# A change to a kernel

A Trainium2 kernel in raw Bass. Each change is traced through the code before it is run; then its result is given, and at the end why.

## The inputs

From the reference program:

~~~python
kernel_name = 'mk_decoder_preln_d1_seqx_r4_a886c4'
~~~

The reference program's inputs, by name, type and shape:

~~~text
x: float32 [4, 1024, 256]
ctx_1024: float32 [4, 77, 256]
L0_attn_WQ: float32 [256, 256]
L0_attn_WK: float32 [256, 256]
L0_attn_WO: float32 [256, 256]
L0_attn_Winv: float32 [256, 256]
L0_attn_U_b: float32 [256, 64]
L0_attn_V_b: float32 [256, 64]
L0_attn_W_b: float32 [256, 64]
L0_attn_bias_b: float32 [256]
L0_attn_U_t: float32 [256, 64]
L0_attn_V_t: float32 [256, 64]
L0_attn_W_t: float32 [256, 64]
L0_attn_X_t: float32 [256, 64]
L0_attn_bias_t: float32 [256]
L0_attn_alpha_bi: float32 []
L0_attn_alpha_tri: float32 []
L0_xattn_q_w: float32 [256, 256]
L0_xattn_k_w: float32 [256, 256]
L0_xattn_norm_w: float32 [256]
L0_xattn_gate_w: float32 [256, 256]
L0_xattn_gate_b: float32 [256]
L0_ffn_w_gate: float32 [704, 256]
L0_ffn_w_up: float32 [704, 256]
L0_ffn_w_down: float32 [256, 704]
~~~

## The kernel

This version passes the check below. Parts that the changes do not touch are left out, as marked.

~~~python
from contextlib import ExitStack
import concourse.bass as bass
from concourse import mybir
F32 = mybir.dt.float32
F32R = mybir.dt.float32r
BF16 = mybir.dt.bfloat16
I32 = mybir.dt.int32
ALU = mybir.AluOpType
ACT = mybir.ActivationFunctionType
AX = mybir.AxisListType
P = 128
LN_EPS = 1e-5
RMS_EPS = 1e-6
QBLOCK = 16
# ... lines 15 to 20 left out
START = 1
def decoder_layer(nc, x, ctx_in, WQ, WK, WO, Winv, U_b, V_b, W_b, bias_b, U_t, V_t, W_t, X_t, bias_t,
                  alpha_bi, alpha_tri, q_w, k_w, norm_w, gate_w, gate_b, w_gate, w_up, w_down, out):
    B, S, D = x.shape
    C = ctx_in.shape[1]
    R = U_b.shape[1]
    I = w_gate.shape[0]
    KD = D // P
    TPB = S // P
    NT = B * TPB
    HALF = TPB // 2
    HTOK = HALF * P
    KI = -(-I // P)
    ILAST = I - (KI - 1) * P
    CH = I // 2
    XB = D // QBLOCK
    HB = I // QBLOCK
    CTX0 = P - C
    SCALE = float(D) ** -0.5
    assert D == 2 * P and HTOK == 512 and R == 64 and CH <= 512 and C <= P and CH % QBLOCK == 0
# ... lines 41 to 47 stand in the diff
        def sem(name):
            return ctx.enter_context(nc.semaphore(name))
        ident = sb("ident", [P, P])
        ident16 = sb("ident16", [P, P], BF16)
        causal = sb("causal", [P, P], BF16)
        ones = sb("ones", [P, 1])
        tok = sb("tok", [P, TPB], I32)
        inv_count = sb("inv_count", [P, TPB])
# ... lines 56 to 78 left out
        att_w = sb("att_w", [P, KD, D])
# ... lines 80 to 85 left out
        xn = sb("xn", [P, HALF, D])
        xnT = sb("xnT", [P, KD, HTOK])
        scanA = sb("scanA", [P, HTOK])
        scanD = sb("scanD", [R, HTOK])
        scanE = sb("scanE", [R, HTOK])
        zE = sb("zE", [R, HTOK])
# ... lines 92 to 97 left out
        nT = sb("nT", [P, KD, S])
        tT = sb("tT", [P, KD, S])
# ... lines 100 to 117 left out
        RPB = RAW // B
        RBLK = RPB // QBLOCK
# ... lines 120 to 123 left out
        assert RAW <= 9 * KD * D and RPB % QBLOCK == 0 and RAW % B == 0
        wm = sb("wm", [P, RPB])
        wsc = sb("wsc", [P, 4, RBLK])
# ... lines 127 to 144 left out
        tri0 = over(xn, 2, HTOK)[0:R, 0, :]
        pos = over(tT, S)[0:R + 1, :].bitcast(I32)
        xs = sb("xs", [P, 4, XB])
        hs = sb("hs", [P, 5, HB])
        ps = ctx.enter_context(nc.psum_tensor("ps", [P, 8, 512], F32))
# ... lines 150 to 159 left out
        s_proj, s_used, s_z, s_tri0, s_tri = (sem(n) for n in ("proj", "proj_used", "zE_ready", "tri0_ready", "tri_ready"))
        s_y, s_x1, s_st2, s_mv2, s_fac, s_fc = (sem(n) for n in ("y_ready", "x1_ready", "st2_s", "mv2_s", "factors", "factor_steps"))
        s_n, s_hid, s_v, s_base, s_t2, s_nT, s_tt, s_tT = (sem(n) for n in ("n_ready", "hid_ready", "V_ready", "base_ready", "t2", "nT_ready", "tt", "tT_ready"))
        s_g, s_gz, s_th = (sem(n) for n in ("gate_ready", "gz_ready", "th_ready"))
        s_S, s_mx, s_nb, s_exp, s_pt, s_pT, s_pv = (sem(n) for n in ("logits", "max_s", "nbias_s", "exp_done", "pt", "pT_ready", "pv"))
        s_ri, s_d, s_e, s_x2, s_st3, s_mv3 = (sem(n) for n in ("ri", "dmix1", "dmix2", "x2_ready", "st3_s", "mv3_s"))
# ... lines 166 to 168 left out
        s_pad, s_wsc, s_wy, s_wm, s_ws, s_wchain = (sem(n) for n in ("pad_cleared", "w_scales", "w_scaled", "w_rounder", "w_sum", "w_chain"))
        s_lo, s_neg, s_xy, s_hy = (sem(n) for n in ("xq_low_ready", "mean3_ready", "xy_ready", "hy_ready"))
        s_wlo = sem("w_low_ready")
        s_wq = sem("weights_quant")
# ... lines 173 to 184 left out
        def _(sp):
# ... lines 186 to 191 left out
            load(2, (wo, rows(WO)), (ub2[:, :, 0:R], rows(U_b)), (ut[:], rows(U_t)),
                 (bb[:], bias_b.rearrange("(j p) -> p j", p=P)), (bt[:], bias_t.rearrange("(j p) -> p j", p=P)),
                 (alphas[:, 0:1], alpha_bi.broadcast_to([P, 1])), (alphas[:, 1:2], alpha_tri.broadcast_to([P, 1])))
            load(3, (qw, rows(q_w)), (kw, rows(k_w)), (gw, rows(gate_w)),
                 (norm_col[:], norm_w.rearrange("(j p) -> p j", p=P)),
                 (norm_row[:], norm_w.rearrange("(a n) -> a n", a=1).broadcast_to([P, D])),
                 (gate_row[:], gate_b.rearrange("(a n) -> a n", a=1).broadcast_to([P, D])))
# ... lines 199 to 207 left out
            with sp.Fori(0, NT) as n:
                sp.wait_ge(s_y3, START + n + 1)
# ... lines 210 to 212 left out
        def _(pool):
            g = nc.gpsimd
            steps = [0]
            g.sem_inc(s_v, START)
# ... lines 217 to 234 left out
            def rstd_half(q, h):
                c = slice(h * HALF, (h + 1) * HALF)
                pool.wait_ge(s_mv1, q + 1)
                g.tensor_tensor(rstd1[:, c], mv[:, c, 1], powers[:, 0, 0:HALF], ALU.add).then_inc(s_ve1, 1)
                pool.wait_ge(s_ve1, q + 1)
                g.tensor_tensor(rstd1[:, c], rstd1[:, c], powers[:, 2, 0:HALF], ALU.pow).then_inc(s_rs1, 1)
            def z_half(q, h):
                pool.wait_ge(s_used, 5 * q + 4)
                if h or not isinstance(q, int) or q:
                    pool.wait_ge(s_tri, q)
                g.tensor_tensor(zE[:], scanE[:], inv_row[:, h * HTOK:(h + 1) * HTOK],
                                ALU.mult).then_inc(s_z, 1)
            def factors_half(b, h):
                q = b * 2 + h
                c = slice(h * HALF, (h + 1) * HALF)
                pool.wait_ge(s_mv2, q + 1)
                var = mv2[:, c, 1]
                seq = [
                    (sm[:, 0, c], var, powers[:, 0, 0:HALF], ALU.add),
                    (sm[:, 1, c], sm[:, 0, c], powers[:, 2, 0:HALF], ALU.pow),
                    (sm[:, 2, c], sm[:, 1, c], sm[:, 1, c], ALU.mult),
                    (sm[:, 3, c], sm[:, 2, c], var, ALU.mult),
                    (sm[:, 4, c], sm[:, 3, c], powers[:, 1, 0:HALF], ALU.add),
                    (sm[:, 5, c], sm[:, 4, c], powers[:, 2, 0:HALF], ALU.pow),
                    (sm[:, 6, c], sm[:, 4, c], powers[:, 3, 0:HALF], ALU.pow),
                    (sm[:, 7, c], sm[:, 1, c], sm[:, 5, c], ALU.mult),
                ]
                for k, (o, a, w, op) in enumerate(seq):
                    g.tensor_tensor(o, a, w, op).then_inc(s_fc, 1)
                    pool.wait_ge(s_fc, q * len(seq) + (k + 1))
                g.sem_inc(s_fac, 1)
            def values_half(b, h):
                q = b * 2 + h
                pool.wait_ge(s_n, q + 1)
                pool.wait_ge(s_pv, START + b * TPB)
                for i in range(h * HALF, (h + 1) * HALF):
                    last = g.tensor_tensor(V[:, i, :], nrm[:, i % HALF, :], norm_row[:], ALU.mult)
                last.then_inc(s_v, 1)
                pool.wait_ge(s_hid, q + 1)
                for i in range(h * HALF, (h + 1) * HALF):
                    last = g.tensor_tensor(X[:, b * TPB + i, :], X[:, b * TPB + i, :], hid[:, i, :], ALU.add)
                last.then_inc(s_base, 1)
# ... lines 277 to 311 stand in the diff
                batch(b, True)
            batch(B - 1, False)
            pool.wait_ge(s_mv3, NT)
            g.tensor_tensor(rstd3[:, 0, :], mv3[:, :, 1], powers[:, 0, :], ALU.add).then_inc(s_r3, 1)
            pool.wait_ge(s_r3, 1)
            g.tensor_tensor(rstd3[:, 0, :], rstd3[:, 0, :], powers[:, 2, :], ALU.pow).then_inc(s_r3, 1)
            def round_x(m):
                pool.wait_ge(s_xm, m + 1)
# ... lines 320 to 325 left out
                g.tensor_tensor(xq.rearrange("p (b k) -> p b k", k=QBLOCK), xy.rearrange("p (b k) -> p b k", k=QBLOCK),
                                xs[:, 1, :].unsqueeze(2).broadcast_to([P, XB, QBLOCK]), ALU.mult).then_inc(s_xq, 1)
# ... lines 328 to 344 left out
        def _(act):
            a = nc.scalar
            for s_ in (s_exp, s_pT, s_hqT):
                a.sem_inc(s_, START)
            def xnT_half(q, h):
                for j in range(2):
                    act.wait_ge(s_t1, q * 2 + (j + 1))
                    act.wait_ge(s_proj, q * 5)
                    a.activation(xnT[:, :, j * 2 * P:(j + 1) * 2 * P],
                                 ps[:, 6 + j, :].rearrange("p (k n) -> p k n", k=KD), ACT.Copy).then_inc(s_xnT, 1)
# ... lines 355 to 365 stand in the diff
            def exp_tile(b, i):
                n = b * TPB + i
                act.wait_ge(s_nb, n + 1)
                if i >= 2:
                    act.wait_ge(s_pt, b * CPB + chunk0[i - 1])
                L = (i + 2) * P
                a.activation(prob[:, i % 2, CTX0:L], flat[:, CTX0:L], ACT.Exp, bias=nbias[:, i:i + 1],
                             scale=SCALE, accum_out=rsum[:, i:i + 1]).then_inc(s_exp, 1)
            def turn_tile(b, i):
                if i >= 2:
                    act.wait_ge(s_pv, START + b * TPB + (i - 1))
                for c, blocks in enumerate(chunks[i]):
                    k = chunk0[i] + c
                    act.wait_ge(s_pt, b * CPB + (k + 1))
                    bank, m0, m = 3 + k % 2, blocks[0], len(blocks)
                    if m0 == 0:
                        a.activation(probT[0:C, i % 2, 0, :], ps[0:C, bank, 0:P], ACT.Copy)
                        last = a.activation(probT[:, i % 2, 1:m, :], ps[:, bank, P:m * P], ACT.Copy)
                    else:
# ... lines 385 to 407 stand in the diff
            a.activation(gwT[:], ps[:, 2, :].rearrange("p (j n) -> p j n", j=KD), ACT.Copy).then_inc(prep_ev, 1)
            act.wait_ge(prep_mm, 6)
            a.activation(ctxT[:, 0, :], ps[:, 5, 0:B * C], ACT.Copy)
            a.activation(ctxT[:, 1, :], ps[:, 6, 0:B * C], ACT.Copy).then_inc(prep_ev, 1)
            act.wait_ge(prep_mm, 7)
            for m in range(KD):
                last = a.activation(proj_w[:, m, :], ps[:, m, 0:6 * R], ACT.Copy)
            last.then_inc(prep_ev, 1)
            act.wait_ge(prep_mm, 8)
            a.activation(out_w1[:], ps[:, 2, 0:D], ACT.Copy)
            a.activation(out_w2[:], ps[0:R + 1, 3, 0:D], ACT.Copy).then_inc(prep_ev, 1)
            act.wait_ge(prep_mm, 9)
            for m in range(KD):
                last = a.activation(ctx_keys[:, m, :], ps[:, 4 + m, 0:B * C], ACT.Copy)
# ... lines 422 to 427 stand in the diff
            for t in range(2 * KD):
                dst = (wg_h, wu_h)[t // KD]
                act.wait_ge(s_wt, t + 1)
                a.activation(dst[:, t % KD, :].rearrange("p (c n) -> p c n", c=2),
                             ps[:, 2 * (t % 2):2 * (t % 2) + 2, 0:CH], ACT.Copy).then_inc(s_wT, 1)
            act.wait_ge(s_wt, 2 * KD + 3)
            for t in range(2):
                a.activation(wdT[:, 2 * t:2 * t + 2, :], ps[:, 4 + t, :], ACT.Copy)
            a.activation(wdT[:, 4, :], ps[:, 6, 0:D], ACT.Copy)
            a.activation(wdT[0:ILAST, KI - 1, :], ps[0:ILAST, 6, D:2 * D], ACT.Copy).then_inc(s_wT, 1)
# ... lines 438 to 443 left out
            def x_high(m, u):
                act.wait_ge(s_t3, m + 1)
                a.activation(xq_h[:, u, :, :], ps[:, 4, 0:KD * P].rearrange("p (k n) -> p k n", k=KD),
                             ACT.Copy).then_inc(s_xqT, 1)
            def down_turn(n):
                act.wait_ge(s_th2, n + 1)
                act.wait_ge(s_dn, START + n)
                a.activation(hqT[:, 0:4, :], ps[:, 5, :].rearrange("p (k n) -> p k n", n=P), ACT.Copy)
                a.activation(hqT[:, 4, :], ps[:, 6, 0:P], ACT.Copy)
                a.activation(hqT[0:ILAST, 5, :], ps[0:ILAST, 6, P:2 * P], ACT.Copy).then_inc(s_hqT, 1)
# ... lines 454 to 483 left out
        def _(pe):
            mm = nc.tensor.matmul
            turn = nc.tensor.transpose
            for s_ in (s_pv, s_t2, s_dn):
                nc.tensor.sem_inc(s_, START)
            pe.wait_ge(s_const, 1)
            pe.wait_ge(w_in[0], 48)
            for m in range(KD):
                for k in range(KD):
                    last = mm(ps[:, 0, m * P:(m + 1) * P], winv[:, k, m * P:(m + 1) * P], vwb[:, k, :],
# ... lines 494 to 496 left out
            for j in range(KD):
                for i in range(KD):
                    last = turn(ps[:, 1, j * D + i * P:j * D + (i + 1) * P], wo[:, i, j * P:(j + 1) * P], ident[:])
            last.then_inc(prep_mm, 1)
            pe.wait_ge(w_in[3], 16 * 6)
            for j in range(KD):
                for i in range(KD):
                    last = turn(ps[:, 2, j * D + i * P:j * D + (i + 1) * P], gw[:, i, j * P:(j + 1) * P], ident[:])
            last.then_inc(prep_mm, 1)
            for bank, (a_, b_) in ((3, (qw, kw)), (4, (kw, qw))):
                for m in range(KD):
                    for k in range(KD):
                        last = mm(ps[:, bank, m * D:(m + 1) * D], a_[:, k, m * P:(m + 1) * P], b_[:, k, :],
# ... lines 510 to 512 left out
            for k in range(KD):
                for b in range(B):
                    last = turn(ps[:, 5 + k, b * C:(b + 1) * C], ctx_rows[:, b, k * P:(k + 1) * P], ident[0:C, 0:C])
# ... lines 516 to 519 left out
            for m in range(KD):
                c = slice(m * P, (m + 1) * P)
                for dst, w_, r_ in ((0, wk, vwb[:, :, R:2 * R]), (R, wk, inner[:, :, 0:R]), (2 * R, wq, vwb[:, :, 0:R]),
                                    (3 * R, wq, inner[:, :, R:2 * R]), (4 * R, wk, wt[:, :, :]), (5 * R, wq, vt[:, :, :])):
                    for k in range(KD):
                        last = mm(ps[:, m, dst:dst + R], w_[:, k, c], r_[:, k, :], start=(k == 0), stop=(k == KD - 1))
# ... lines 526 to 528 left out
            for k in range(KD):
                mm(ps[:, 2, 0:D], ub2[:, k, :], woT[:, k, :], start=(k == 0), stop=(k == KD - 1))
            for k in range(KD):
                last = mm(ps[0:R + 1, 3, 0:D], ut2[:, k, :], woT[:, k, :], start=(k == 0), stop=(k == KD - 1))
            last.then_inc(prep_mm, 1)
            pe.wait_ge(prep_v, 6)
            pe.wait_ge(prep_ev, 3)
            for m in range(KD):
                for k in range(KD):
# ... lines 538 to 547 stand in the diff
                    for k in range(KD):
                        for t in range(2):
                            last = turn(ps[:, 6 + j, (k * 2 + t) * P:(k * 2 + t + 1) * P],
                                        xn[:, j * 2 + t, k * P:(k + 1) * P], ident[:])
                    last.then_inc(s_t1, 1)
            def proj_half(q, h):
                tiles = [(P, lambda k: proj_w[:, k, 0:2 * R]), (P, lambda k: proj_w[:, k, 2 * R:4 * R]),
                         (R, lambda k: proj_w[:, k, 4 * R:5 * R]), (R, lambda k: xt[:, k, :]),
                         (R, lambda k: proj_w[:, k, 5 * R:6 * R])]
                pe.wait_ge(s_xnT, q * 2 + 2)
                for t, (m, w_) in enumerate(tiles):
                    if t >= 2:
                        pe.wait_ge(s_used, q * 5 + (t - 1))
                    for k in range(KD):
                        last = mm(ps[0:m, 6 + t % 2, :], w_(k), xnT[:, k, :], start=(k == 0), stop=(k == KD - 1))
                    last.then_inc(s_proj, 1)
# ... lines 564 to 572 stand in the diff
                    mm(o, bi[:, c], out_w1[:], start=True, stop=False)
                    mm(o, tri[:, c], out_w2[:], start=False, stop=True).then_inc(s_y, 1)
# ... lines 575 to 595 stand in the diff
                if i >= 2 and i % 2 == 0:
                    pe.wait_ge(s_gz, b * TPB + i)
                for k in range(KD):
                    last = mm(ps[:, 2, (i % 2) * D:(i % 2 + 1) * D], nT[:, k, i * P:(i + 1) * P], gwT[:, k, :],
                              start=(k == 0), stop=(k == KD - 1))
                last.then_inc(s_g, 1)
            def logits_tile(b, i):
                if i == 0:
                    pe.wait_ge(s_tT, b * 4 + 2)
                else:
                    pe.wait_ge(s_exp, START + b * TPB + i)
                if i == HALF:
                    pe.wait_ge(s_tT, b * 4 + 4)
# ... lines 609 to 612 left out
                for k in range(KD):
                    mm(flat[:, CTX0:P], nT[:, k, q], ctx_keys[:, k, bass.ds(b * C, C)] if not isinstance(b, int) else
                       ctx_keys[:, k, b * C:(b + 1) * C], start=(k == 0), stop=(k == KD - 1))
                for lo in [v for v in (P, 512, 1024) if v < L]:
                    hi = min(L, (lo // 512 + 1) * 512)
                    diag = hi == L
                    for k in range(KD):
                        last = mm(flat[:, lo:hi], tT[:, k, q], nT[:, k, lo - P:hi - P], start=(k == 0),
                                  stop=(k == KD - 1 and not diag), skip_group_check=diag)
                    if diag:
                        last = mm(flat[:, L - P:L], ident16[:], causal[:], start=False, stop=True,
                                  skip_group_check=True)
                last.then_inc(s_S, 1)
            def turn_tile(b, i):
                pe.wait_ge(s_exp, START + b * TPB + (i + 1))
                for c, blocks in enumerate(chunks[i]):
                    k = chunk0[i] + c
                    if k >= 2:
                        pe.wait_ge(s_pT, START + b * CPB + (k - 1))
                    for s_, m in enumerate(blocks):
                        if m == 0:
                            last = turn(ps[0:C, 3 + k % 2, 0:P], prob[:, i % 2, CTX0:P], ident[:])
                        else:
                            last = turn(ps[:, 3 + k % 2, s_ * P:(s_ + 1) * P], prob[:, i % 2, m * P:(m + 1) * P], ident[:])
                    last.then_inc(s_pt, 1)
            def pv_tile(b, i):
                if i:
                    pe.wait_ge(s_d, START + b * TPB + i)
                if i % HALF == 0:
                    pe.wait_ge(s_v, START + b * 2 + (i // HALF + 1))
                pe.wait_ge(s_pT, START + b * CPB + chunk0[i + 1])
                crow = ctx_rows[:, b, :]
                mm(ps[:, 5, 0:D], probT[0:C, i % 2, 0, :], crow, start=True, stop=False)
                for m in range(1, i + 2):
# ... lines 647 to 680 stand in the diff
            for t in range(2 * KD):
                src, k = (wg_r, wu_r)[t // KD], t % KD
                pe.wait_ge(s_wq, B)
                if t == 0:
                    pe.wait_ge(s_x2, NT)
                if t >= 2:
                    pe.wait_ge(s_wlo, t - 1)
                b0 = 2 * (t % 2)
                for r in range(KI):
                    rows_ = P if r < KI - 1 else ILAST
                    lo, hi = r * P, r * P + rows_
                    if lo < CH < hi:
                        turn(ps[:, b0, lo:CH], src[0:CH - lo, r, k * P:(k + 1) * P], ident[0:CH - lo, 0:CH - lo])
                        last = turn(ps[:, b0 + 1, 0:hi - CH], src[CH - lo:rows_, r, k * P:(k + 1) * P],
                                    ident[CH - lo:rows_, CH - lo:rows_])
                    else:
                        bk, off = (b0, lo) if hi <= CH else (b0 + 1, lo - CH)
                        last = turn(ps[:, bk, off:off + rows_], src[0:rows_, r, k * P:(k + 1) * P],
                                    ident[0:rows_, 0:rows_])
                last.then_inc(s_wt, 1)
            for t in range(3):
                for v in range(2):
                    kt = 2 * t + v
                    cols = P if kt < KI - 1 else ILAST
                    for r in range(KD):
                        last = turn(ps[0:cols, 4 + t, v * D + r * P:v * D + (r + 1) * P],
                                    wd_r[:, r, kt * P:kt * P + cols], ident[:])
                last.then_inc(s_wt, 1)
            def x_turn(m, first=False):
# ... lines 710 to 712 left out
                for k in range(KD):
                    last = turn(ps[:, 4, k * P:(k + 1) * P], xq[:, k * P:(k + 1) * P], ident[:])
                last.then_inc(s_t3, 1)
            def gate_up(n, u, c, first=False):
# ... lines 717 to 720 left out
                for bank, wh, wl in ((c, wg_h, wg_l), (2 + c, wu_h, wu_l)):
                    for k in range(KD):
                        mm(ps[:, bank, 0:CH], xq_h[:, u, k, :], wh[:, k, cols], start=(k == 0), stop=False)
                        mm(ps[:, bank, 0:CH], xq_h[:, u, k, :], wl[:, k, cols], start=False, stop=False)
                        last = mm(ps[:, bank, 0:CH], xq_l[:, u, k, :], wh[:, k, cols], start=False,
                                  stop=(k == KD - 1))
                last.then_inc(s_gu, 1)
            def h_turn(n, first=False):
                pe.wait_ge(s_hq, n + 1)
                if not first:
                    pe.wait_ge(s_hqT, START + n)
                for k in range(KI):
                    cols = P if k < KI - 1 else ILAST
                    last = turn(ps[0:cols, 5 + k // 4, (k % 4) * P:(k % 4 + 1) * P], hq[:, k * P:k * P + cols], ident[:])
                last.then_inc(s_th2, 1)
            def down(n):
                pe.wait_ge(s_hqT, START + n + 1)
                pe.wait_ge(s_y3, START + n)
                for k in range(KI):
                    rows_ = P if k < KI - 1 else ILAST
                    last = mm(ps[:, 7, 0:D], hqT[0:rows_, k, :], wdT[0:rows_, k, :], start=(k == 0), stop=(k == KI - 1))
# ... lines 742 to 767 left out
        def _(ve):
            v = nc.vector
            for s_ in (s_d, s_y3):
                v.sem_inc(s_, START)
# ... lines 772 to 786 left out
            for m in range(KD):
                last = v.scalar_tensor_tensor(att_w[:, m, :], ps[:, 3, m * D:(m + 1) * D], norm_col[:, m:m + 1],
# ... lines 789 to 802 left out
            def norm1_half(b, q, h):
                wait_apart(x_in, b * 16 + 16)
                c0 = h * HALF
                for i in range(c0, c0 + HALF):
                    last = v.bn_stats(st[:, i, :], X[:, b * TPB + i, :])
                last.then_inc(s_st1, 1)
                wait_apart(s_st1, q + 1)
                for i in range(c0, c0 + HALF):
                    last = v.bn_aggr(mv[:, i, :], st[:, i, :])
                last.then_inc(s_mv1, 1)
# ... lines 813 to 818 stand in the diff
                last.then_inc(s_xn, 1)
            def sums_half(b, q, h):
                c = slice(h * HTOK, (h + 1) * HTOK)
                def scan(o, part, bank, k):
                    ve.wait_ge(s_proj, q * 5 + k)
                    start = o[:, HTOK - 1:HTOK] if h else 0.0
                    v.tensor_tensor_scan(o[:, :], ones[part, :].broadcast_to([part.stop, HTOK]), ps[part, bank, :], start, ALU.mult,
                                         ALU.add).then_inc(s_used, 1)
                scan(scanA[:, :], slice(0, P), 6, 1)
                ve.wait_ge(s_proj, q * 5 + 2)
                ve.wait_ge(s_used, q * 5 + 1)
                ve.wait_ge(s_y, b * TPB)
                v.tensor_tensor(bi[:, c], scanA[:], ps[:, 7, :], ALU.mult).then_inc(s_used, 1)
                scan(scanD[:, :], slice(0, R), 6, 3)
                if h or not isinstance(q, int) or q:
                    ve.wait_ge(s_z, q)
                scan(scanE[:, :], slice(0, R), 7, 4)
                ve.wait_ge(s_proj, q * 5 + 5)
                v.tensor_tensor(tri0, scanD[:], ps[0:R, 6, :], ALU.mult).then_inc(s_used, 1)
            def tri_half(q, h):
                c = slice(h * HTOK, (h + 1) * HTOK)
                ve.wait_ge(s_used, q * 5 + 5)
                ve.wait_ge(s_z, q + 1)
                v.tensor_tensor(tri[0:R, c], tri0, zE[:], ALU.mult).then_inc(s_tri, 1)
            def x1_half(b, h):
                q = b * 2 + h
                for i in range(h * HALF, (h + 1) * HALF):
                    n = b * TPB + i
                    ve.wait_ge(s_y, b * TPB + (i // 2 * 2 + 2))
                    v.scalar_tensor_tensor(X[:, n, :], ps[:, 6 + i % HALF // 2, (i % 2) * D:(i % 2 + 1) * D], inv_count[:, i:i + 1], X[:, n, :],
                                           ALU.mult, ALU.add).then_inc(s_x1, 1)
                    if i > h * HALF:
                        wait_apart(s_x1, n)
                        v.bn_stats(st2[:, i % HALF - 1, :], X[:, n - 1, :])
                wait_apart(s_x1, b * TPB + (h + 1) * HALF)
                v.bn_stats(st2[:, HALF - 1, :], X[:, b * TPB + ((h + 1) * HALF - 1), :]).then_inc(s_st2, 1)
                wait_apart(s_st2, q + 1)
                for i in range(h * HALF, (h + 1) * HALF):
                    last = v.bn_aggr(mv2[:, i, :], st2[:, i % HALF, :])
                last.then_inc(s_mv2, 1)
            def norm2_half(b, h):
                q = b * 2 + h
                ve.wait_ge(s_fac, q + 1)
                ve.wait_ge(s_t2, START + q * 2)
                ve.wait_ge(s_v, START + q)
                for i in range(h * HALF, (h + 1) * HALF):
                    last = v.tensor_scalar(nrm[:, i % HALF, :], X[:, b * TPB + i, :], mv2[:, i, 0:1], sm[:, 7, i:i + 1],
                                           ALU.subtract, ALU.mult)
                last.then_inc(s_n, 1)
                for i in range(h * HALF, (h + 1) * HALF):
                    last = v.tensor_scalar(hid[:, i, :], X[:, b * TPB + i, :], mv2[:, i, 0:1], sm[:, 1, i:i + 1],
                                           ALU.subtract, ALU.mult)
                last.then_inc(s_hid, 1)
# ... lines 872 to 883 left out
            def mix_tile(b, i):
                n = b * TPB + i
                ve.wait_ge(s_exp, START + n + 1)
                v.reciprocal(rinv[:, i:i + 1], rsum[:, i:i + 1]).then_inc(s_ri, 1)
                ve.wait_ge(s_ri, n + 1)
                ve.wait_ge(s_pv, START + n + 1)
                v.scalar_tensor_tensor(dmix[:, 0, :], ps[:, 5, 0:D], rinv[:, i:i + 1], hid[:, i, :], ALU.mult,
                                       ALU.subtract).then_inc(s_d, 1)
                ve.wait_ge(s_d, START + n + 1)
                ve.wait_ge(s_th, n + 1)
                v.scalar_tensor_tensor(dmix[:, 1, :], th[:, i, :], 1.0, dmix[:, 0, :], ALU.add,
                                       ALU.mult).then_inc(s_e, 1)
                ve.wait_ge(s_e, n + 1)
                ve.wait_ge(s_base, b * 2 + (i // HALF + 1))
                v.scalar_tensor_tensor(X[:, n, :], dmix[:, 1, :], 0.5, X[:, n, :], ALU.mult, ALU.add).then_inc(s_x2, 1)
                wait_apart(s_x2, n + 1)
                v.bn_stats(st3[:], X[:, n, :]).then_inc(s_st3, 1)
                wait_apart(s_st3, n + 1)
                v.bn_aggr(mv3_tile[:], st3[:]).then_inc(s_ag3, 1)
                ve.wait_ge(s_ag3, n + 1)
                v.tensor_copy(mv3[:, n, :], mv3_tile[:]).then_inc(s_mv3, 1)
            def raw_scales(b):
                part = raw[:, bass.ds(b * RPB, RPB)] if not isinstance(b, int) else raw[:, b * RPB:(b + 1) * RPB]
                ve.wait_ge(w_in[5], 16 * 5)
                v.tensor_reduce(wsc[:, 0, :], part.rearrange("p (b k) -> p b k", k=QBLOCK), AX.X, ALU.max,
                                apply_absolute_value=True).then_inc(s_wchain, 1)
                ve.wait_ge(s_wchain, b * 3 + 1)
                v.tensor_scalar(wsc[:, 1, :], wsc[:, 0, :], 1.0 / FP4_TOP, SCALE_FLOOR, ALU.mult, ALU.max)
                v.tensor_scalar(wsc[:, 2, :], wsc[:, 0, :], TIE_DOWN / FP4_TOP, SCALE_FLOOR, ALU.mult,
                                ALU.max).then_inc(s_wchain, 1)
                ve.wait_ge(s_wchain, b * 3 + 2)
                v.reciprocal(wsc[:, 3, :], wsc[:, 2, :]).then_inc(s_wsc, 1)
            def raw_rounder(b):
                part = raw[:, bass.ds(b * RPB, RPB)] if not isinstance(b, int) else raw[:, b * RPB:(b + 1) * RPB]
                ve.wait_ge(s_wy, b + 1)
                v.tensor_scalar(wm[:].bitcast(I32), part.bitcast(I32), EXPONENT_BITS, None,
                                ALU.bitwise_and).then_inc(s_wchain, 1)
# ... lines 921 to 964 stand in the diff
            ve.wait_ge(s_r3, 2)
            v.scalar_tensor_tensor(rstd3[:, 1, :], mv3[:, :, 0], -1.0, rstd3[:, 0, :], ALU.mult,
                                   ALU.mult).then_inc(s_neg, 1)
            for t in range(2 * KD):
                hi, lo = ((wg_h, wg_l), (wu_h, wu_l))[t // KD]
                ve.wait_ge(s_wT, t + 1)
                two = lambda w: w[:, t % KD, :].rearrange("p (c n) -> p c n", c=2)
                v.tensor_tensor(two(lo), ps[:, 2 * (t % 2):2 * (t % 2) + 2, 0:CH], two(hi).bitcast(F32),
                                ALU.subtract).then_inc(s_wlo, 1)
            blk = lambda t: t.rearrange("p (b k) -> p b k", k=QBLOCK)
            wide = lambda s_, nb: s_.unsqueeze(2).broadcast_to([P, nb, QBLOCK])
            XSTEPS, HSTEPS = 4, 4
            def x_max(m, u):
                ve.wait_ge(s_xh, m + 1)
                v.tensor_reduce(xs[:, 0, :], blk(xh[u]), AX.X, ALU.max, apply_absolute_value=True).then_inc(s_xc, 1)
# ... lines 980 to 988 left out
            def x_scaled(m, u):
                ve.wait_ge(s_xc, m * XSTEPS + 3)
                v.tensor_tensor(blk(xy), blk(xh[u]), wide(xs[:, 3, :], XB), ALU.mult).then_inc(s_xy, 1)
# ... lines 992 to 1005 left out
            def h_max(n):
                ve.wait_ge(s_h, n * 2 + 2)
                v.tensor_reduce(hs[:, 0, :], blk(hh), AX.X, ALU.max, apply_absolute_value=True).then_inc(s_hc, 1)
# ... lines 1009 to 1015 left out
            def h_scaled(n, first):
# ... lines 1017 to 1019 left out
                v.tensor_tensor(blk(hy), blk(hh), wide(hs[:, 3, :], HB), ALU.mult).then_inc(s_hy, 1)
# ... lines 1021 to 1028 left out
            def h_rescaled(n, row, first=False):
# ... lines 1030 to 1032 left out
                v.tensor_tensor(blk(hq), blk(ht), wide(hs[:, row, :], HB), ALU.mult).then_inc(s_hq, 1)
            def last_sum(n):
                ve.wait_ge(s_dn, START + n + 1)
# ... lines 1036 to 1104 left out
~~~

## The check

Each version is built for the chip and then run in the instruction-level simulator with its race detector on. The run must end, and the outputs must be finite and agree with the reference within bounds. A version can fail by a data race, a semaphore race, a deadlock, NaN or inf, wrong values, a read of memory that it has not written, or a refusal by the build. The simulator fills memory that was never written with NaN and refuses most reads of bytes that still belong to an earlier tile. The race detector takes semaphore waits and drains, with what follows from them, as order. Queue order serves between TensorE's matmuls and transposes, except in the row-tile case below; on another engine it does not order a compute instruction's write after an earlier compute instruction's read, whatever the distance. It also counts as data races, when nothing orders them, two engines on one PSUM bank and 32-partition quadrant, reads included; two matmuls from different row tiles of one tiling mode into one bank and quadrant; and two Pool instructions in which different Q7 cores both read or both write the same 16 partitions, the cores being counted from each operand's start partition. A wait on an engine's compute instruction covers its earlier compute instructions. Most reads of SBUF or PSUM bytes last written under another tensor's name are refused, padding included.

## Change 1, to the kernel above

~~~diff
--- before.py
+++ after.py
@@ -41,7 +41,9 @@
     chunks = [[list(range(c, min(c + 4, i + 2))) for c in range(0, i + 2, 4)] for i in range(TPB)]
     chunk0 = [sum(len(c) for c in chunks[:i]) for i in range(TPB + 1)]
     CPB = chunk0[TPB]
-    GATES = [[0, 1], [], [2, 3], [4, 5], [], [6, 7], [], [], []]
+    T2_BANK = (0, 1, 6, 7)
+    TT_BANK = (1, 6)
+    GATES = [[0, 1], [], [], [2, 3], [], [4, 5], [6, 7], [], [], []]
     with ExitStack() as ctx:
         def sb(name, shape, dt=F32):
             return ctx.enter_context(nc.sbuf_tensor(name, shape, dt))
@@ -277,35 +279,44 @@
             def wait_apart(col, sem_, value):
                 pool.wait_ge(sem_, value)
                 g.tensor_tensor(pool_carrier[:, col:col + 1], powers[:, 0, 0:1], powers[:, 1, 0:1], ALU.add)
-            def raw_quarter(b):
+            def raw_part(b):
                 part = raw[:, bass.ds(b * RPB, RPB)] if not isinstance(b, int) else raw[:, b * RPB:(b + 1) * RPB]
-                blk = part.rearrange("p (b k) -> p b k", k=QBLOCK)
-                wide = lambda k: wsc[:, k, :].unsqueeze(2).broadcast_to([P, RBLK, QBLOCK])
+                return part, part.rearrange("p (b k) -> p b k", k=QBLOCK)
+            def raw_scaled(b):
+                part, blk = raw_part(b)
                 wait_apart(0, s_wsc, b + 1)
-                g.tensor_tensor(blk, blk, wide(3), ALU.mult).then_inc(s_wy, 1)
+                g.tensor_tensor(blk, blk, wsc[:, 3, :].unsqueeze(2).broadcast_to([P, RBLK, QBLOCK]),
+                                ALU.mult).then_inc(s_wy, 1)
+            def raw_rounded(b):
+                part, blk = raw_part(b)
                 wait_apart(1, s_wm, b + 1)
                 g.tensor_tensor(part, part, wm[:], ALU.add).then_inc(s_ws, 1)
                 wait_apart(2, s_ws, b * 2 + 1)
                 g.tensor_tensor(part, part, wm[:], ALU.subtract).then_inc(s_ws, 1)
                 wait_apart(3, s_ws, b * 2 + 2)
-                g.tensor_tensor(blk, blk, wide(1), ALU.mult).then_inc(s_wq, 1)
+                g.tensor_tensor(blk, blk, wsc[:, 1, :].unsqueeze(2).broadcast_to([P, RBLK, QBLOCK]),
+                                ALU.mult).then_inc(s_wq, 1)
             def batch(b, more):
-                factors_half(b, 1)
                 values_half(b, 1)
                 if more:
                     rstd_half(b * 2 + 2, 0)
                     z_half(b * 2 + 2, 0)
                     rstd_half(b * 2 + 3, 1)
-                raw_quarter(b)
+                raw_scaled(b)
+                if more:
+                    factors_half(b + 1, 0)
+                raw_rounded(b)
                 if more:
                     z_half(b * 2 + 3, 1)
-                    factors_half(b + 1, 0)
+                    factors_half(b + 1, 1)
                     values_half(b + 1, 0)
             pool.wait_ge(prep_v, 1)
-            for h in range(2):
-                rstd_half(h, h)
-                z_half(h, h)
+            rstd_half(0, 0)
+            rstd_half(1, 1)
+            z_half(0, 0)
             factors_half(0, 0)
+            z_half(1, 1)
+            factors_half(0, 1)
             pool.wait_ge(w_in[3], 16 * 6)
             values_half(0, 0)
             with pool.Fori(0, B - 1) as b:
@@ -355,11 +366,11 @@
             def nT_pair(b, j):
                 act.wait_ge(s_t2, START + b * 4 + (j + 1))
                 a.activation(nT[:, :, j * 2 * P:(j + 1) * 2 * P],
-                             ps[:, 4 + j, :].rearrange("p (k n) -> p k n", k=KD), ACT.Copy).then_inc(s_nT, 1)
+                             ps[:, T2_BANK[j], :].rearrange("p (k n) -> p k n", k=KD), ACT.Copy).then_inc(s_nT, 1)
             def tT_half(b, h):
                 for m in range(KD):
                     act.wait_ge(s_tt, b * 4 + (h * 2 + m + 1))
-                    a.activation(tT[:, m, h * HTOK:(h + 1) * HTOK], ps[:, 6 * h + m, :], ACT.Copy).then_inc(s_tT, 1)
+                    a.activation(tT[:, m, h * HTOK:(h + 1) * HTOK], ps[:, TT_BANK[h] + m, :], ACT.Copy).then_inc(s_tT, 1)
             def gate_tile(b, i):
                 act.wait_ge(s_gz, b * TPB + (i + 1))
                 a.activation(th[:, i, :], gz[:, i % 2, :], ACT.Tanh, scale=0.5).then_inc(s_th, 1)
@@ -385,23 +396,26 @@
                         last = a.activation(probT[:, i % 2, m0:m0 + m, :], ps[:, bank, 0:m * P], ACT.Copy)
                     last.then_inc(s_pT, 1)
             def batch(b, more):
-                nT_pair(b, 0)
-                nT_pair(b, 1)
-                tT_half(b, 0)
-                for i in range(TPB + 1):
+                for i in range(TPB + 2):
                     if i < TPB:
                         exp_tile(b, i)
+                    if 1 <= i <= TPB:
+                        turn_tile(b, i - 1)
                     if i == 1:
                         nT_pair(b, 2)
                         nT_pair(b, 3)
                     if i == 2:
                         tT_half(b, 1)
-                    if more and i in (3, 5):
-                        xnT_half(b * 2 + (2 + (i - 3) // 2), (i - 3) // 2)
-                    if i:
-                        turn_tile(b, i - 1)
+                    if more and i == 3:
+                        xnT_half(b * 2 + 2, 0)
                     for t in GATES[i]:
                         gate_tile(b, t)
+                    if more and i == 5:
+                        xnT_half(b * 2 + 3, 1)
+                    if more and i == TPB:
+                        nT_pair(b + 1, 0)
+                        nT_pair(b + 1, 1)
+                        tT_half(b + 1, 0)
             act.wait_ge(prep_mm, 2)
             a.activation(woT, ps[:, 1, :].rearrange("p (j n) -> p j n", j=KD), ACT.Copy).then_inc(prep_ev, 1)
             act.wait_ge(prep_mm, 3)
@@ -422,6 +436,9 @@
             last.then_inc(prep_ev, 1)
             for h in range(2):
                 xnT_half(h, h)
+            nT_pair(0, 0)
+            nT_pair(0, 1)
+            tT_half(0, 0)
             with act.Fori(0, B - 1) as b:
                 batch(b, True)
             batch(B - 1, False)
@@ -538,10 +555,10 @@
                     last = mm(ps[:, 4 + m, 0:B * C], att_wT[:, k, m * P:(m + 1) * P], ctxT[:, k, :],
                               start=(k == 0), stop=(k == KD - 1))
             last.then_inc(prep_mm, 1)
-            def t1_half(q, h):
+            def t1_half(b, q, h):
                 pe.wait_ge(s_xn, q + 1)
                 if h:
-                    pe.wait_ge(s_used, q * 5)
+                    pe.wait_ge(s_x1, b * TPB + HALF)
                 elif not isinstance(q, int):
                     pe.wait_ge(s_tT, q * 2)
                 for j in range(2):
@@ -564,9 +581,9 @@
             def y_half(b, h):
                 pe.wait_ge(s_tri, b * 2 + (h + 1))
                 if h == 0:
+                    pe.wait_ge(s_used, b * 10 + 5)
+                else:
                     pe.wait_ge(s_used, b * 10 + 10)
-                else:
-                    pe.wait_ge(s_x1, b * TPB + HALF)
                 for i in range(h * HALF, (h + 1) * HALF):
                     c = slice(i * P, (i + 1) * P)
                     o = ps[:, 6 + i % HALF // 2, (i % 2) * D:(i % 2 + 1) * D]
@@ -575,21 +592,17 @@
             def t2_pair(b, j):
                 pe.wait_ge(s_n, b * 2 + (j // 2 + 1))
                 if j == 0:
-                    pe.wait_ge(s_pT, START + b * CPB)
-                if j == 1:
-                    pe.wait_ge(s_d, START + b * TPB)
+                    pe.wait_ge(s_exp, START + b * TPB)
                 for k in range(KD):
                     for t in range(2):
-                        last = turn(ps[:, 4 + j, (k * 2 + t) * P:(k * 2 + t + 1) * P],
+                        last = turn(ps[:, T2_BANK[j], (k * 2 + t) * P:(k * 2 + t + 1) * P],
                                     nrm[:, (j * 2 + t) % HALF, k * P:(k + 1) * P], ident[:])
                 last.then_inc(s_t2, 1)
             def tt_half(b, h):
                 pe.wait_ge(s_nT, b * 4 + (h * 2 + 2))
-                if h == 0:
-                    pe.wait_ge(s_exp, START + b * TPB)
                 for m in range(KD):
                     for k in range(KD):
-                        last = mm(ps[:, 6 * h + m, :], att_w[:, k, m * P:(m + 1) * P], nT[:, k, h * HTOK:(h + 1) * HTOK],
+                        last = mm(ps[:, TT_BANK[h] + m, :], att_w[:, k, m * P:(m + 1) * P], nT[:, k, h * HTOK:(h + 1) * HTOK],
                                   start=(k == 0), stop=(k == KD - 1))
                     last.then_inc(s_tt, 1)
             def gate_tile(b, i):
@@ -647,34 +660,45 @@
                     last = mm(ps[:, 5, 0:D], probT[:, i % 2, m, :], V[:, m - 1, :], start=False, stop=(m == i + 1))
                 last.then_inc(s_pv, 1)
             def batch(b, more):
-                t2_pair(b, 0)
-                t2_pair(b, 1)
-                y_half(b, 1)
-                tt_half(b, 0)
-                for i in range(TPB + 1):
+                for i in range(TPB + 2):
                     if i < TPB:
                         logits_tile(b, i)
+                    if more and i == 5:
+                        y_half(b + 1, 0)
+                    if 1 <= i <= TPB:
+                        turn_tile(b, i - 1)
                     if i == 1:
                         t2_pair(b, 2)
                         t2_pair(b, 3)
                     if i == 2:
                         tt_half(b, 1)
-                    if more and i in (3, 5):
-                        t1_half(b * 2 + (2 + (i - 3) // 2), (i - 3) // 2)
-                    if more and i in (4, 6):
-                        proj_half(b * 2 + (2 + (i - 4) // 2), (i - 4) // 2)
-                    if more and i == 7:
-                        y_half(b + 1, 0)
+                    if more and i == 3:
+                        t1_half(b + 1, b * 2 + 2, 0)
+                    if more and i == 4:
+                        proj_half(b * 2 + 2, 0)
+                    if more and i == TPB:
+                        t2_pair(b + 1, 0)
+                        t2_pair(b + 1, 1)
                     for t in GATES[i]:
                         gate_tile(b, t)
-                    if i:
-                        turn_tile(b, i - 1)
-                        pv_tile(b, i - 1)
+                    if more and i == 6:
+                        proj_half(b * 2 + 3, 1)
+                    if i >= 2:
+                        pv_tile(b, i - 2)
+                    if more and i == 5:
+                        t1_half(b + 1, b * 2 + 3, 1)
+                    if more and i == 7:
+                        y_half(b + 1, 1)
+                    if more and i == TPB:
+                        tt_half(b + 1, 0)
             pe.wait_ge(prep_ev, 6)
             for h in range(2):
-                t1_half(h, h)
+                t1_half(0, h, h)
                 proj_half(h, h)
-            y_half(0, 0)
+                y_half(0, h)
+            t2_pair(0, 0)
+            t2_pair(0, 1)
+            tt_half(0, 0)
             with pe.Fori(0, B - 1) as b:
                 batch(b, True)
             batch(B - 1, False)
@@ -813,6 +837,7 @@
             def xn_half(b, q, h):
                 ve.wait_ge(s_rs1, q + 1)
                 ve.wait_ge(s_t1, q * 2)
+                ve.wait_ge(s_tri, q)
                 for i in range(h * HALF, (h + 1) * HALF):
                     last = v.tensor_scalar(xn[:, i % HALF, :], X[:, b * TPB + i, :], mv[:, i, 0:1], rstd1[:, i:i + 1],
                                            ALU.subtract, ALU.mult)
@@ -921,44 +946,51 @@
                 ve.wait_ge(s_wchain, b * 3 + 3)
                 v.tensor_scalar(wm[:], wm[:], 1.0, ROUNDER, ALU.max, ALU.mult).then_inc(s_wm, 1)
             def batch(b, more):
-                x1_half(b, 1)
-                for i in range(TPB + 1):
+                for i in range(TPB + 2):
                     if i < TPB:
                         max_tile(b, i)
                     if i == 1:
                         norm2_half(b, 1)
-                    if more and i == 1:
-                        norm1_half(b + 1, b * 2 + 2, 0)
-                    if more and i == 2:
-                        xn_half(b + 1, b * 2 + 2, 0)
-                    if more and i in (4, 6):
-                        sums_half(b + 1, b * 2 + (2 + (i - 4) // 2), (i - 4) // 2)
-                    if more and i == 4:
-                        tri_half(b * 2 + 2, 0)
-                        norm1_half(b + 1, b * 2 + 3, 1)
+                    if more:
+                        if i == 1:
+                            norm1_half(b + 1, b * 2 + 2, 0)
+                        if i == 2:
+                            xn_half(b + 1, b * 2 + 2, 0)
+                        if i == 4:
+                            sums_half(b + 1, b * 2 + 2, 0)
+                            tri_half(b * 2 + 2, 0)
+                        if i == 5:
+                            x1_half(b + 1, 0)
+                            xn_half(b + 1, b * 2 + 3, 1)
                     for t in GATES[i]:
                         gate_tile(b, t)
                     if i == 4:
                         raw_scales(b)
-                    if i:
-                        mix_tile(b, i - 1)
-                    if more and i == 4:
-                        xn_half(b + 1, b * 2 + 3, 1)
+                    if more and i == 6:
+                        sums_half(b + 1, b * 2 + 3, 1)
+                    if i >= 2:
+                        mix_tile(b, i - 2)
                     if i == 5:
                         raw_rounder(b)
-                    if more and i == 6:
-                        tri_half(b * 2 + 3, 1)
-                    if more and i == 7:
-                        x1_half(b + 1, 0)
-                if more:
-                    norm2_half(b + 1, 0)
-            for h in range(2):
-                norm1_half(0, h, h)
-                xn_half(0, h, h)
-                sums_half(0, h, h)
-                tri_half(h, h)
+                    if more:
+                        if i == 3:
+                            norm1_half(b + 1, b * 2 + 3, 1)
+                        if i == 6:
+                            norm2_half(b + 1, 0)
+                        if i == 7:
+                            tri_half(b * 2 + 3, 1)
+                            x1_half(b + 1, 1)
+            norm1_half(0, 0, 0)
+            xn_half(0, 0, 0)
+            norm1_half(0, 1, 1)
+            sums_half(0, 0, 0)
+            tri_half(0, 0)
+            xn_half(0, 1, 1)
             x1_half(0, 0)
+            sums_half(0, 1, 1)
             norm2_half(0, 0)
+            tri_half(1, 1)
+            x1_half(0, 1)
             with ve.Fori(0, B - 1) as b:
                 batch(b, True)
             batch(B - 1, False)
~~~

### Trace

1. Hunks in order.
- Constants: T2_BANK (0,1,6,7), TT_BANK (1,6), and a GATES list of 10 entries.
- Pool: `raw_quarter` is split in two; `factors_half(b+1, 0)` sits between the parts and `factors_half(b+1, 1)` after the second z. The prologue is reordered.
- ACT: nT_pair and tT_half use the new banks. The batch runs TPB+2 trips, and the next batch's nT and tT half 0 come at i=8.
- PE: t1_half(h=1) waits on s_x1. y_half waits on s_used +5 or +10. t2_pair drops its s_pT and s_d waits. tt_half drops s_exp. pv is two trips late.
- VE: xn_half gains a wait on s_tri. Mix is two trips late; x1, norm2 and tri move.

2. Constants: TPB=8, HALF=4, chunk0=[0,1,2,3,5,7,9,11,14], CPB=14. The loops run i=0..9, GATES has indices 0..9, and mix/pv cover i-2=0..7. Every tile is visited once.

3. Prologue: does it lock?
- PE runs t1(0), proj(0), y(0,0), then t1(1), which waits `s_x1 >= 4`.
- VE runs norm1(0), xn(0), norm1(1), sums(0), tri(0), xn(1), x1(0,0). xn(1) needs s_rs1 2, s_t1 2 and s_tri 1.
- Pool reaches rstd(1) on s_mv1 2, which VE posts before sums(0). z(0) then needs s_used 4.
- x1(0,0) needs s_y 4 from y(0,0), which needs s_tri 1 and s_used 5. All are posted earlier.
- norm2(0,0) needs s_fac 1, and factors(0,0) precedes z(1) on Pool. tri(1) needs s_z 2, with s_used 9 from sums(1). Everything advances.

4. Banks 6 and 7 in a steady batch. PE writes them as follows:
- i=1: t2 pairs 2 and 3. s_n 2b+2 comes from norm2(b,1), which VE issues after x1(b,1), so y(b,1) has been read.
- i=2: tt half 1, after s_nT 4b+4.
- i=3: t1(2b+2), after s_tT 4b+4.
- i=4: proj, after s_xnT, with s_used for reuse.
- i=5: y(b+1,0) on s_used 10(b+1)+5, so tri0 and scanE have read. Its end is t1(2b+3) on s_x1 8(b+1)+4.
- i=6: proj. i=7: y(b+1,1) on s_used 10(b+1)+10.

Each reader is covered.

5. Banks 0, 1 and 2. At i=8 t2_pair(b+1,0) waits `s_exp` START+8(b+1), so exp 7 has finished, and max 7 precedes it. tt_half(b+1,0) overwrites bank 1 after s_nT 4(b+1)+2, so nT_pair 1 has read it. For bank 2, VE's gates 6 and 7 come before max 7, hence before exp 7. logits(b+1,0) waits s_tT 4(b+1)+2, so banks 1 and 2 are drained before gates 0 and 1.

6. Bank 5 lost `s_d START + b * TPB`. Can pv(b,0) at i=2 overwrite mix(b-1,7)'s input? PE has already waited for exp(b,0), which depends on VE max(b,0), issued after mix(b-1,7). A wait on that VE instruction covers the read. Banks 3 and 4: pv(b-1,7) waited for s_pT START+14b before turn k=0.

7. Turns. At trip i, ACT turn i-1 waits for pv(i-3), which PE issued at trip i-1. Turn 7 has k=11,12,13. k=13 needs chunk 11 evicted, and ACT needs pv 5 for that, issued at PE trip 7. probT[i%2] stays protected, and exp's prob reuse waits for the turn of tile i-2. No cycle.

8. Full wait cycle with b=0.
- VE i=4: sums(2), tri(2). Pool z(2) follows values(0,1) and rstd(2).
- VE i=5: x1(1,0) takes y(1,0), which PE issues before turn 4. xn(3) needs s_rs1 4: norm1 ran at i=3, Pool's rstd(3) follows z(2). s_t1 is 6 and s_tri 3.
- Pool raw_scaled(0) has s_wsc from VE i=4. factors(1,0) takes s_mv2 3, and raw_rounded takes s_wm from VE i=5.
- VE i=6: sums(3), mix 4, then norm2(1,0) on s_fac 3.
- VE i=7: tri(3) on s_z 4, then x1(1,1).
- PE i=8 has s_n 3; ACT i=8 evicts and lets tt_half pass. pv 7 at i=9 has s_d from mix 6.

A middle b shifts every number equally. The last batch omits the next-batch blocks on all four engines.

9. Shared SBUF.
- tri0 lies in xn. New `ve.wait_ge(s_tri, q)` holds xn's write until tri(q-1) has read it.
- norm2(b+1,0) writes hid 0..3 at i=6. Mixes 0..3 are done, s_d waits cover their reads, and Pool's hid reads are covered by s_base. nrm is guarded by s_t2 START+4(b+1) and s_v START+2b+2.
- nT half 0 is rewritten after s_t2, which follows all logits and gates on PE. Its completions are in program order.
- bi halves are disjoint, and their next batch waits on s_y.
- scanA's rewrite at h=1 follows s_proj, whose PE chain waited on s_x1, later on VE than the old scans.
- wsc for b+1 follows VE's wait on s_z 2b+4, which Pool posts after raw_rounded(b).

10. Gates 6 and 7 moved to i=6, where VE does max 6 before them. Does logits 7, which writes bank 2 at L=1152, still follow VE's read? With `more`, proj_half's s_used waits follow those gates. In the last batch proj is absent, pv 4 only needs mix 3, and logits 7 needs exp 6, which comes from max 6. Only a wait in lines 609 to 612 could order it. Those lines are left out; they must define L and q and have room for a guard, so no fault can be shown. Gate pairs: mix i needs s_th, and tile 2's gate at trip 3 precedes mix 2 at trip 4.

11. Names and operands: `raw_part` returns both views, wsc rows keep their broadcast, and ACT and VE read PSUM in the same forms. Matmul outputs stay within one bank each. nrm and hid are declared in unseen lines, so an overlay there cannot be judged.

12. Weighing: no printed line yields a cycle, a stale read or an unordered bank. The riskiest new access is logits 7 on bank 2 behind gates 6 and 7 in the final batch, resting on unseen lines. Among printed ones it is pv(b,0) on bank 5, closed by `pe.wait_ge(s_exp, START + b * TPB + i)` in logits_tile. The forecast is a pass, with a data race as the remaining risk.

Verdict before the run: it passes the check (chance of passing: 80 in 100).

### Result

The version passed the check.

## Why change 1 passed

A near version failed with a data race:

~~~text
RaceCondition: Single-core race (core 0)
WRITE(xn) without proper synchronization with prior op READ(xn) which is DVE instruction #45, but this WRITE is only synchronized with DVE instructions through #44.
Prior Instruction I-2502 : DVE TensorTensor wait:S[zE_ready]>=1 out=[dt.float32@tri_set:[[1024, 64], [1, 512]]] in=[dt.float32@xn_set:[[1024, 64], [1, 512]], dt.float32@zE_set:[[512, 64], [1, 512]]] op=AluOpType.mult  update:S[tri_ready]++1
[cut]
~~~

From that version to this one:

~~~diff
--- before.py
+++ after.py
@@ -838,4 +838,5 @@
                 ve.wait_ge(s_rs1, q + 1)
                 ve.wait_ge(s_t1, q * 2)
+                ve.wait_ge(s_tri, q)
                 for i in range(h * HALF, (h + 1) * HALF):
                     last = v.tensor_scalar(xn[:, i % HALF, :], X[:, b * TPB + i, :], mv[:, i, 0:1], rstd1[:, i:i + 1],
~~~

`tri0` is laid over `xn`, so `tri_half` reads the bytes that the next `xn_half` overwrites. In the old prologue `norm1_half(0, 1, 1)` came after `tri_half(0, 0)`. Its `s_mv1` increment let Pool post `s_rs1` 2, so `ve.wait_ge(s_rs1, q + 1)` covered the earlier read too.

Change 1 moves that norm1 ahead of `sums_half(0, 0, 0)` and puts `xn_half(0, 1, 1)` straight after `tri_half(0, 0)`. Both old waits, `s_rs1` at 2 and `s_t1` at 2, can then be met by work issued before the read.

The near version lacks only `ve.wait_ge(s_tri, q)`. Its message names the read: a TensorTensor waiting for `zE_ready` at 1, reading `xn_set`, incrementing `tri_ready`. That is `tri_half(0, 0)`. The write is likely `xn_half(0, 1, 1)`, synchronized only through DVE instruction #44, while the read is #45. With the line, q=1 waits for `tri_ready` 1.

The deciding rule is the check's: on the Vector engine queue order does not put a write after an earlier read. In the loop, `x1_half(b + 1, 0)` waits for its own `s_x1` between tri and xn, and would cover the read there (without the new wait: not run).

On a chip. No chip run of this version is shown, and a pass in the simulator leaves that open.

The trace in hindsight. Step 9 decided it: `tri0` lies in `xn`, and the new wait holds the write until `tri(q-1)` has read. It did not say why the old waits stopped sufficing. Step 12 ranked `pv(b,0)` on bank 5 as the riskiest printed access, while the near version failed at `xn`.



Step 10 rested on left-out lines for `logits_tile` of tile 7 against gates 6 and 7 on bank 2 in the last batch, and step 11 on unseen overlays of `nrm` and `hid`. The pass settles both for the checker only. Steps 5 and 6 also take the body of `max_tile` as given.

To carry over. When Vector instructions are reordered around a buffer laid over another, check which semaphore wait before the overwrite is met only by the last read itself or by compute issued after it; a producer moved ahead of that read no longer covers it.
